# A change to a kernel

A Trainium2 kernel in raw Bass. Each change is traced through the code before it is run; then its result is given, and at the end why.

## The inputs

From the reference program:

~~~python
kernel_name = 'mk_seq_preln_d1_jaxref_r8_81d390'
~~~

The reference program's inputs, by name, type and shape:

~~~text
L0_attn_x: float32 [16, 256, 128]
L0_attn_Wq: float32 [128, 128]
L0_attn_Wk: float32 [128, 128]
L0_attn_Wv: float32 [128, 128]
L0_attn_Wo: float32 [128, 128]
L0_ffn_Wg: float32 [128, 8]
L0_ffn_W1: float32 [8, 128, 512]
L0_ffn_b1: float32 [8, 512]
L0_ffn_W2: float32 [8, 512, 128]
L0_ffn_b2: float32 [8, 128]
L0_ffn_Ws1: float32 [128, 512]
L0_ffn_bs1: float32 [512]
L0_ffn_Ws2: float32 [512, 128]
L0_ffn_bs2: float32 [128]
~~~

## The kernel

This version passes the check below. Parts that the changes do not touch are left out, as marked.

~~~python
from contextlib import ExitStack
import numpy as np
import concourse.bass as bass
from concourse import mybir
F32 = mybir.dt.float32
BF16 = mybir.dt.bfloat16
I32 = mybir.dt.int32
U32 = mybir.dt.uint32
ALU = mybir.AluOpType
ACT = mybir.ActivationFunctionType
AX = mybir.AxisListType
P = 128
B, S, E = 16, 256, 128
H = 16
D = E // H
QT = S // P
NT = B * QT
G = 4
HG = H // G
UNITS = H // 2
ROWS = 32
NE, F = 8, 512
FC = F // P
SHARED = NE
TOPK = 2
# ... lines 26 to 28 left out
TT = 256
TQ = TT // P
# ... lines 31 to 34 left out
XW = E + 1
# ... lines 36 to 40 left out
REC_L, REC_W2, REC_B1, REC_B2, REC = F // 2, F, 2 * F, 2 * F + FC, 2 * F + FC + E
# ... lines 42 to 73 left out
def wait(eng, sem, value):
    if isinstance(value, int) and value <= 0:
        return
    eng.wait_ge(sem, value)
def wait_apart(eng, passed, *waits):
    for sem, value in waits:
# ... lines 80 to 94 left out
def block_kernel(nc, x, Wq, Wk, Wv, Wo, Wg, W1, b1, W2, b2, Ws1, bs1, Ws2, bs2, consts, out):
    ctx = ExitStack()
    with ctx:
        def sb(name, shape, dt=F32):
            return ctx.enter_context(nc.sbuf_tensor(name, shape, dt))
        def sem(name):
            return ctx.enter_context(nc.semaphore(name))
        dq = [nc.dram_tensor(f"dq{i}", [H, ROWS, S], BF16, kind="Internal").ap() for i in range(2)]
        dk = [nc.dram_tensor(f"dk{i}", [H, ROWS, S], BF16, kind="Internal").ap() for i in range(2)]
        xrows = nc.dram_tensor("xrows", [XROWS, XW], F32, kind="Internal").ap()
        orows = nc.dram_tensor("orows", [OROWS, E], F32, kind="Internal").ap()
        xs = sb("xs", [P, NT + 2, E])
        cst = sb("cst", [P, NCONST])
        records = sb("records", [P, NE + 1, REC])
# ... lines 109 to 112 left out
        pad_row = sb("pad_row", [P, XW])
        starts = sb("starts", [P, TILES + XB], I32)
        experts = sb("experts", [P, TILES + XB], I32)
        def con(name, rows=P):
            o, w = COL[name]
            return cst[0:rows, o:o + w]
        phase1 = ExitStack()
        def sb1(name, shape, dt=F32):
            return phase1.enter_context(nc.sbuf_tensor(name, shape, dt))
        wraw = sb1("wraw", [P, 4, E])
        wqT, wkT, wvT = sb1("wqT", [P, E]), sb1("wkT", [P, E]), sb1("wvT", [P, E])
        woT = sb1("woT", [P, E])
        wg = sb1("wg", [P, NE])
        b1r = sb1("b1r", [(NE + 1) * FC, P])
        b2r = sb1("b2r", [1, (NE + 1) * E])
        ones_f = sb1("ones_f", [1, P])
        ident_b, tri_b, ones_b = sb1("ident_b", [P, P], BF16), sb1("tri_b", [P, P], BF16), sb1("ones_b", [P, P], BF16)
        fill = sb1("fill", [P, 2, G, S], BF16)
        st1 = sb1("st1", [P, NT, 6])
        mv1 = sb1("mv1", [P, NT, 2])
        ve1, y1, t1 = sb1("ve1", [P, NT]), sb1("y1", [P, NT + 2]), sb1("t1", [P, NT])
# ... lines 134 to 151 stand in the diff
        st2, mv2 = sb1("st2", [P, QT, 6]), sb1("mv2", [P, QT, 2])
        ve2, y2, t2, nmr2 = sb1("ve2", [P, QT]), sb1("y2", [P, QT]), sb1("t2", [P, QT]), sb1("nmr2", [P, QT])
        xrow = [sb1(f"xrow{i}", [P, QT, TOPK, XW]) for i in range(2)]
        idrun = sb1("idrun", [P, QT * TOPK])
        x2nT = sb1("x2nT", [P, S])
        lg, v8 = sb1("lg", [P, QT, NE]), sb1("v8", [P, QT, 8])
# ... lines 158 to 160 left out
        taken = sb1("taken", [P, QT, NE], BF16)
        taken_sum = sb1("taken_sum", [P, NE], BF16)
        place = sb1("place", [P, QT, NE])
# ... lines 164 to 174 stand in the diff
            wo_ps x2_r x2c y0_r n2c xrow_r x2keep id_r idc x2t_ps x2nT_r xkeep rt_ps lg_r rtc v8_r keep_r taken_r pos_ps pos_r posc slot_r
# ... lines 176 to 190 stand in the diff
                iteration(i, i % 2)
            with eng.Fori(6, B - 2, 2) as i:
# ... lines 193 to 196 left out
        with nc.Block() as block:
            @block.sync
            def _(sp):
# ... lines 200 to 202 left out
                for n in range(4):
                    sp.dma_start(xs[:, 8 * n:8 * n + 8, :], x.rearrange("b (q p) e -> p (b q) e", p=P)[:, 8 * n:8 * n + 8, :]).then_inc(s["x_in"], 16)
                sp.dma_start(wg[:, :], Wg).then_inc(s["w_in"], 16)
                sp.dma_start(b1r[0:NE * FC, :], b1.rearrange("e (f p) -> (e f) p", p=P)).then_inc(s["b_in"], 16)
                sp.dma_start(b1r[NE * FC:, :], bs1.rearrange("(f p) -> f p", p=P)).then_inc(s["b_in"], 16)
                sp.dma_start(b2r[:, 0:NE * E], b2.rearrange("(o e) h -> o (e h)", o=1)).then_inc(s["b_in"], 16)
                sp.dma_start(b2r[:, NE * E:], bs2.rearrange("(o h) -> o h", o=1)).then_inc(s["b_in"], 16)
                sp.wait_ge(s["fill_r"], 3)
                for i in range(2):
                    sp.dma_start(dq[i].rearrange("(g j) r t -> (j r) g t", g=G), fill[:, 0, :, :]).then_inc(s["fill_out"], 16)
# ... lines 213 to 219 stand in the diff
                sp.dma_start(w1f[:, 0:NE, :], W1.rearrange("e h f -> h e f")).then_inc(s["w1_in"], 16)
                sp.dma_start(w1f[:, NE, :], Ws1).then_inc(s["w1_in"], 16)
                w2v = records[:, :, REC_W2:REC_B1].rearrange("p e (f h) -> p e f h", f=FC)
                for e in range(NE):
# ... lines 224 to 230 stand in the diff
                        sp.wait_ge(s["ka_zero"], 1)
                    for j in range(HG):
                        sp.dma_start(ka[par][ROWS * j:ROWS * (j + 1), at, j, :], dk[par].rearrange("(g j) r t -> j r g t", g=G)[j][:, at, :]).then_inc(s_ld[half], 16)
                def iteration(i, par):
                    nxt = 1 - par
                    if has(i, -1):
# ... lines 237 to 260 stand in the diff
            @block.gpsimd
            def _(pool):
                nc.gpsimd.memset(fill[:, 0, :, :], 0.0).then_inc(s["fill_r"], 1)
                nc.gpsimd.memset(fill[:, 1, :, :], 1.0).then_inc(s["fill_r"], 1)
                nc.gpsimd.memset(pad_row[:, 0:E], 0.0)
                nc.gpsimd.memset(pad_row[:, E:].bitcast(I32), SKIP).then_inc(s["fill_r"], 1)
# ... lines 267 to 269 left out
                for i in range(2):
                    nc.gpsimd.memset(vx[i][:, :, :, :], 0.0).then_inc(s["init_r"], 1)
# ... lines 272 to 275 left out
                def layer_norm_in(b, par):
                    if isinstance(b, int) and b == 0:
                        pool.wait_ge(s["ln1"], 1)
                    wait(pool, s["xt_ps"], b)
# ... lines 280 to 282 left out
                    nc.gpsimd.tensor_tensor(xn[:, :, :], xn[:, :, :], nmr1[:, at].unsqueeze(2).to_broadcast([P, QT, E]), ALU.add).then_inc(s["xn_r"], 1)
# ... lines 284 to 300 left out
                def keep_columns(b):
# ... lines 302 to 304 left out
                    nc.gpsimd.tensor_copy(x2nT_all[:, bass.ds(S * b, S)], x2nT[:, :]).then_inc(s["xkeep"], 1)
                def scatter(b, par):
                    pool.wait_ge(s["v8_r"], b + 1)
                    nc.gpsimd.tensor_copy(logits[:, bass.ds(QT * b, QT), :], lg[:, :, :])
                    nc.gpsimd.tensor_copy(top8[:, bass.ds(QT * b, QT), :], v8[:, :, :]).then_inc(s["keep_r"], 1)
# ... lines 310 to 322 left out
                def iteration(i, par):
                    nxt = 1 - par
# ... lines 325 to 337 left out
            def _(act):
                def iteration(i, par):
                    nxt = 1 - par
                    for u in range(UNITS):
# ... lines 342 to 367 stand in the diff
                            wait(act, s["ott_ps"], G * (b - 1) + g + 1)
                            nc.scalar.activation(oT[:, g, :], ps_pv[:, 0:S], ACT.Copy).then_inc(s["ot_r"], 1)
# ... lines 370 to 396 stand in the diff
            @block.tensor
            def _(pe):
# ... lines 399 to 402 left out
                nc.tensor.matmul(ps_s1[0][:, 1, 0:E], wraw[:, 2, :], con("ident"), start=True, stop=True)
                nc.tensor.matmul(ps_s1[0][:, 1, E:2 * E], wraw[:, 3, :], con("ident"), start=True, stop=True).then_inc(s["set_ps"], 1)
                pe.wait_ge(s["b_in"], 64)
                nb = (NE + 1) * FC
                nc.tensor.transpose(ps_pv[:, 0:nb], b1r[:, :], con("ident", nb)[:, 0:nb]).then_inc(s["set_ps"], 1)
# ... lines 408 to 443 stand in the diff
                    if u == 5 and has(i, 3):
# ... lines 445 to 511 stand in the diff
                            if u % 4 == 0:
                                pe.wait_ge(s_ld[u // 4], LOADS * (i + 1))
                            j = 2 * (u % 2)
                            for q in range(QT):
                                wait(pe, s["max_r"], QT * (UNITS * i + u - 1) + q + 1)
                                nc.tensor.matmul(ps_s1[q][:, :, :], qa[par][:, g, q * P:(q + 1) * P], ka[par][:, g, j:j + 2, :],
                                                 start=True, stop=True).then_inc(s["s1_ps"], 1)
                        step_a(i, par, u)
                        b, k, lag = pass2_at(i, u)
# ... lines 521 to 540 stand in the diff
                                    last = nc.tensor.matmul(ps_pv[ROWS * j:ROWS * (j + 1), 0:S], vx[bp][:, q, HG * g + j, :], probs[g % 2][:, j, q, :],
                                                            start=q == 0, stop=q == QT - 1, tile_position=(0, ROWS * j))
                            last.then_inc(s["pv_ps"], 1)
# ... lines 544 to 551 stand in the diff
                nc.vector.tensor_copy(ident_b[:, :], con("ident"))
                nc.vector.tensor_copy(tri_b[:, :], con("tri"))
                nc.vector.memset(ones_b[:, :], 1.0)
                nc.vector.memset(taken_sum[:, :], 0.0)
                nc.vector.tensor_copy(idrun[:, :], con("ids")).then_inc(s["tsum_r"], 1)
                dve.wait_ge(s["w_in"], 16 * 5)
                nc.vector.memset(ones_f[:, :], 1.0).then_inc(s["ones_r"], 1)
# ... lines 559 to 577 left out
                nc.vector.tensor_scalar(nmr1[:, 0:NT], t1[:, :], -1.0, None, ALU.mult).then_inc(s["ln1"], 1)
                dve.wait_ge(s["set_ps"], 3)
                nc.vector.tensor_copy(wqT[:, :], ps_s1[0][:, 0, 0:E])
                nc.vector.tensor_copy(wkT[:, :], ps_s1[0][:, 0, E:])
# ... lines 582 to 602 stand in the diff
                    for q in range(QT):
                        last = nc.vector.bn_stats(st2[:, q, :], x2[:, q, :])
                    c(last)
                    for q in range(QT):
                        last = nc.vector.bn_aggr(mv2[:, q, :], st2[:, q, :])
                    c(last)
                    c(nc.vector.tensor_scalar(ve2[:, :], mv2[:, :, 1], EPS, None, ALU.add))
                    c(nc.vector.tensor_scalar(t2[:, :].bitcast(I32), ve2[:, :].bitcast(I32), 1, None, ALU.logical_shift_right))
                    nc.vector.tensor_scalar(y2[:, :].bitcast(I32), t2[:, :].bitcast(I32), -1.0, MAGIC, ALU.mult, ALU.add).then_inc(s["y0_r"], 1)
                    wait(dve, s["scat"], 16 * QT * TOPK * (b - 1))
                    nc.vector.tensor_copy(xrow[par][:, :, :, E:].bitcast(I32).rearrange("p q k o -> p (q k) o"), idrun[:, :].unsqueeze(2)).then_inc(s["id_r"], 1)
                    nc.vector.tensor_scalar(idrun[:, :], idrun[:, :], float(TOPK * S), None, ALU.add).then_inc(s["idc"], 1)
                    dve.wait_ge(s["idc"], b + 1)
# ... lines 616 to 622 stand in the diff
                    last.then_inc(s["v8_r"], 1)
                    wait_apart(dve, s["passed"], (s["v8_r"], b + 1))
# ... lines 625 to 630 left out
                    c(nc.vector.tensor_tensor(onehot[:, :, :, :].rearrange("p q k e -> p (q k) e"), con("iota8").unsqueeze(1).to_broadcast([P, n, NE]),
                                              idxf[:, :, :].rearrange("p q k -> p (q k)").unsqueeze(2).to_broadcast([P, n, NE]), ALU.is_equal))
# ... lines 633 to 639 stand in the diff
                    c(nc.vector.tensor_tensor(placed[:, :, :, :], onehot[:, :, :, :], place[:, :, :].unsqueeze(2).to_broadcast([P, QT, TOPK, NE]), ALU.mult))
                    c(nc.vector.tensor_reduce(slotf[:, :], placed[:, :, :, :].rearrange("p q k e -> p (q k) e"), AX.X, ALU.add))
                    wait(dve, s["scat"], 16 * QT * TOPK * (b - 1))
                    nc.vector.tensor_copy(slot[par][:, :], slotf[:, :]).then_inc(s["slot_r"], 1)
                    c(nc.vector.tensor_tensor(taken_sum[:, :], taken_sum[:, :], taken[:, 0, :], ALU.add))
                    c.done()
                    nc.vector.tensor_tensor(taken_sum[:, :], taken_sum[:, :], taken[:, 1, :], ALU.add).then_inc(s["tsum_r"], 1)
                def iteration(i, par):
                    for u in range(UNITS):
                        if has(i, 0):
                            if u == 0:
                                wait(dve, s["m_r"], i)
# ... lines 652 to 662 stand in the diff
                            normalise(i - 2, 2)
                        if u == 3 and has(i, 3):
                            route(i - 3)
                        if u == 4 and has(i, 2):
# ... lines 667 to 692 stand in the diff
    full = sb("full", [P, NE, NS])
    ntile, tbase, total = sb("ntile", [P, NE]), sb("tbase", [P, NE]), sb("total", [P, 1])
# ... lines 695 to 706 left out
    el = sb("el", [P, NT, NE + 1])
    esum, wt = sb("esum", [P, NT]), sb("wt", [P, 2, NT])
# ... lines 709 to 717 stand in the diff
    s_og, s_fin = ([sem(f"f_{n}{j}") for j in range(2)] for n in ("og", "fin"))
    NCH = NT // CH
    ROUNDS = TILES // XB
    with nc.Block() as block:
        @block.sync
        def _(sp):
            def fetch(r, j):
                wait_apart(sp, passed, (s_out[j], 16 * TQ * r))
                row = sp.value_load(starts[0:1, bass.ds(r * XB + j, 1)], min_val=0, max_val=XROWS - TT)
                sp.dma_start(xg[j][:, :, :], xrows[bass.ds(row, TT), :].rearrange("(q p) w -> p q w", p=P)).then_inc(s_in[j], 16)
            sp.wait_ge(list_r, 1)
            sp.wait_ge(pads_out, 16 * NE * TQ)
# ... lines 730 to 734 left out
            for j in range(XB):
                sp.wait_ge(s_out[j], 16 * TQ * ROUNDS)
# ... lines 737 to 750 left out
        def _(pe):
            def turn(r, j):
                t = r * XB + j
                pe.wait_ge(s_in[j], 16 * (r + 1))
                wait(pe, s["xlo_r"], t + NS - 1)
# ... lines 756 to 793 left out
            def step(r, j):
# ... lines 795 to 810 left out
        def _(act):
            act.wait_ge(s["wt_d"], 1)
            nc.scalar.activation(el[:, :, :], dl[:, :, :], ACT.Exp).then_inc(s["wt_e"], 1)
            def silu(n, m, w):
                act.wait_ge(s["h_ps"], n + 1)
                wait(act, s["y_ps"], n - 1)
# ... lines 817 to 828 left out
        def _(dve):
            def parts(n, m, src):
                wait(dve, s["h_ps"], n - XT + 1)
                nc.vector.tensor_copy(xT[m][:, 0, :], src).then_inc(s["xhi_r"], 1)
                dve.wait_ge(s["xhi_r"], n + 1)
                nc.vector.tensor_tensor(xT[m][:, 1, :], src, xT[m][:, 0, :], ALU.subtract).then_inc(s["xlo_r"], 1)
            def shared_parts(n, m):
                parts(n, m, x2nT_all[:, bass.ds(n * TT, TT)])
            def shared_out(n, par):
                dve.wait_ge(s["y_ps"], n + 1)
                wait(dve, s["ysh_r"], 2 * n)
                nc.vector.tensor_tensor(ysh[:, :, :], ps_y[par], records[:, SHARED:SHARED + 1, REC_B2:].to_broadcast([P, TQ, E]), ALU.add).then_inc(s["y_r"], 1)
                dve.wait_ge(s["y_r"], n + 1)
                at = bass.ds(n * TQ, TQ)
                nc.vector.scalar_tensor_tensor(xs[:, at, :], ysh[:, :, :], SHARED_SCALE, xs[:, at, :], ALU.mult, ALU.add).then_inc(s["ysh_r"], 2)
            for n in range(3):
                shared_parts(n, n)
            nc.vector.tensor_tensor(dl[:, :, 0:NE], logits[:, 0:NT, :], top8[:, 0:NT, 0:1].to_broadcast([P, NT, NE]), ALU.subtract)
# ... lines 847 to 853 stand in the diff
            c(nc.vector.tensor_tensor(full[:, :, :], cnt[:, :].unsqueeze(2).to_broadcast([P, NE, NS]), con("steps").unsqueeze(1).to_broadcast([P, NE, NS]), ALU.is_gt))
            c(nc.vector.tensor_reduce(ntile[:, :], full[:, :, :], AX.X, ALU.add))
            c(nc.vector.tensor_tensor(low[:, :, :], con("lower").rearrange("p (a b) -> p a b", b=NE), ntile[:, :].unsqueeze(1).to_broadcast([P, NE, NE]), ALU.mult))
# ... lines 857 to 881 left out
            def routed_parts(t, j):
                e = dve.value_load(experts[0:1, bass.ds(t, 1)], min_val=0, max_val=NE - 1)
                wait(dve, s["y_r"], t + NS - XT + 1)
                nc.vector.tensor_copy(rec[j % XT][:, :], records[:, bass.ds(e, 1), :].rearrange("p o w -> p (o w)")).then_inc(s["rec_r"], 1)
                dve.wait_ge(s["xt_ps"], t + 1)
                parts(t + NS, j % XT, ps_t[j % 2][:, 0:TT])
            def bias(r, j):
                t = r * XB + j
                dve.wait_ge(s["y_ps"], t + NS + 1)
                wait(dve, s_out[j], 16 * TQ * r)
                nc.vector.tensor_tensor(yb[j][:, :, :], ps_y[j % 2], rec[j % XT][:, REC_B2:].unsqueeze(1).to_broadcast([P, TQ, E]), ALU.add).then_inc(s["y_r"], 1)
# ... lines 893 to 904 left out
            def step(r, j):
# ... lines 906 to 968 left out
~~~

## The check

Each version is built for the chip and then run in the instruction-level simulator with its race detector on. The run must end, and the outputs must be finite and agree with the reference within bounds. A version can fail by a data race, a semaphore race, a deadlock, NaN or inf, wrong values, a read of memory that it has not written, or a refusal by the build. The simulator fills memory that was never written with NaN and refuses most reads of bytes that still belong to an earlier tile. The race detector takes semaphore waits and drains, with what follows from them, as order. Queue order serves between TensorE's matmuls and transposes, except in the row-tile case below; on another engine it does not order a compute instruction's write after an earlier compute instruction's read, whatever the distance. It also counts as data races, when nothing orders them, two engines on one PSUM bank and 32-partition quadrant, reads included; two matmuls from different row tiles of one tiling mode into one bank and quadrant; and two Pool instructions in which different Q7 cores both read or both write the same 16 partitions, the cores being counted from each operand's start partition. A wait on an engine's compute instruction covers its earlier compute instructions. Most reads of SBUF or PSUM bytes last written under another tensor's name are refused, padding included.

## Change 1, to the kernel above

~~~diff
--- before.py
+++ after.py
@@ -134,18 +134,19 @@
         nmr1 = sb1("nmr1", [P, NT + 2])
         xn = sb1("xn", [P, QT, E])
         xnT = [sb1(f"xnT{i}", [P, S]) for i in range(2)]
-        qk_hi, qk_lo = sb1("qk_hi", [P, 2, S], BF16), sb1("qk_lo", [P, 2, S], BF16)
+        qk_parts = sb1("qk_parts", [P, 6, S], BF16)
+        qk_hi, qk_hi2, qk_lo = qk_parts[:, 0:5:4, :], qk_parts[:, 1:6:4, :], qk_parts[:, 2:4, :]
         qk_sq = sb1("qk_sq", [P, 2, S])
         var_hi, var_lo = sb1("var_hi", [H, 2, S], BF16), sb1("var_lo", [H, 2, S], BF16)
         qa = [sb1(f"qa{i}", [P, G, S], BF16) for i in range(2)]
         ka = [sb1(f"ka{i}", [P, G, HG, S], BF16) for i in range(2)]
         vx = [sb1(f"vx{i}", [P, QT, H, ROWS]) for i in range(2)]
         negmax = sb1("negmax", [P, QT, H])
-        m_parts = sb1("m_parts", [P, QT, 2, H], BF16)
-        mT = sb1("mT", [2 * H, S], BF16)
+        m_parts = sb1("m_parts", [P, QT, G, 2, HG], BF16)
+        mT = sb1("mT", [2 * HG, G, S], BF16)
         probs = [sb1(f"probs{i}", [P, HG, QT, S]) for i in range(2)]
         oT = sb1("oT", [P, G, S])
-        rden = sb1("rden", [P, QT, HG])
+        rden = sb1("rden", [P, G, QT, HG])
         on = sb1("on", [P, QT, E])
         onT = sb1("onT", [P, S])
         x2 = sb1("x2", [P, QT, E])
@@ -164,11 +165,12 @@
         placed = sb1("placed", [P, QT, TOPK, NE])
         slotf = sb1("slotf", [P, QT * TOPK])
         slot = [sb1(f"slot{i}", [P, QT * TOPK], I32) for i in range(2)]
-        ps_s1 = [ctx.enter_context(nc.psum_tensor(f"ps_s1{q}", [P, 2, S], F32)) for q in range(QT)]
-        ps_st = [ctx.enter_context(nc.psum_tensor(f"ps_st{i}", [P, 2, QT, S], F32)) for i in range(2)]
-        ps_pv = ctx.enter_context(nc.psum_tensor("ps_pv", [P, 512], F32))
-        ps_mi = ctx.enter_context(nc.psum_tensor("ps_mi", [P, 512], F32))
-        ps_mib = ps_mi[:, :].bitcast(BF16)
+        ps = ctx.enter_context(nc.psum_tensor("ps", [P, 8, 512], F32))
+        ps_s1 = [ps[:, q, :].rearrange("p (a t) -> p a t", a=2) for q in range(QT)]
+        ps_st = [ps[:, 2 + a, :] for a in range(2)]
+        ps_pv = ps[:, 4, :]
+        STEPS = "VAR MT OTT1 OTT2 X2T RT OTT3 V POS T ONT QK WO OTT0".split()
+        mi = {n: ps[:, 5 + k % 3, :] for k, n in enumerate(STEPS)}
         names = """x_in c_in w_in b_in w1_in w2_in fill_out set_ps set_r vx_init ka_zero fill_r init_r ln1 ln1c ones_r
             xn_r xnc xt_ps xnT_r qk_ps qk_hi_r sq_r qk_lo_r var_ps var_hi_r var_lo_r rows_out
             max_r m_r mc mt_ps mt_r mrow_in s1_ps st_ps exp_r pv_ps ot_r ott_ps rd_r on_r ont_ps onT_r v_ps v_r
@@ -176,15 +178,15 @@
             tsum_r scat cnt_ps pads_out split_r passed""".split()
         s = {n: sem("s_" + n) for n in names}
         s_ld = [sem(f"s_ld{half}") for half in range(2)]
-        LOADS = 16 * (1 + HG)
+        LOADS, ROWS_OUT, MROWS = 16 * (1 + HG), 16 * 6, 16 * 2
         FIRST, LAST = -2, B + 3
         def has(i, lag):
             return 0 <= i - lag < B if isinstance(i, int) else True
         def pass2_at(i, u):
-            return (i - 1, u - 3, 1) if u >= 3 else (i - 2, u + 5, 2)
+            return (i - 1, u - 2, 1) if u >= 2 else (i - 2, u + 6, 2)
         def pv_at(i, u):
-            k = (u - 4) % UNITS
-            b, lag = (i - 1, 1) if u >= 4 else (i - 2, 2)
+            k = (u - 3) % UNITS
+            b, lag = (i - 1, 1) if u >= 3 else (i - 2, 2)
             return b, (k // 2 if k % 2 else None), lag
         def run(eng, iteration):
             for i in range(FIRST, 6):
@@ -213,7 +215,7 @@
                     sp.dma_start(dk[i].rearrange("(g j) r t -> (j r) g t", g=G), fill[:, 0, :, :]).then_inc(s["fill_out"], 16)
                 sp.wait_ge(s["fill_out"], 64)
                 for i in range(2):
-                    sp.dma_start(dk[i][:, 27:29, :], fill[0:2 * H, 1, 0, :]).then_inc(s["fill_out"], 16)
+                    sp.dma_start(dk[i][:, 3 * D + 3:3 * D + 5, :], fill[0:2 * H, 1, 0, :]).then_inc(s["fill_out"], 16)
                 for q in range(TQ):
                     sp.dma_start(xrows[DUMMY + q * P:DUMMY + (q + 1) * P, :], pad_row[:, :]).then_inc(s["fill_out"], 16)
                 sp.wait_ge(s["fill_out"], 64 + 16 * (2 + TQ))
@@ -224,7 +226,7 @@
                     sp.dma_start(w2v[:, e, :, :], W2[e].rearrange("(f p) h -> p f h", p=P)).then_inc(s["w2_in"], 16)
                 sp.dma_start(w2v[:, NE, :, :], Ws2.rearrange("(f p) h -> p f h", p=P)).then_inc(s["w2_in"], 16)
                 def load(b, par, half):
-                    wait(sp, s["st_ps"], UNITS * (b - 2) + 4 * half + 4)
+                    wait(sp, s["st_ps"], H * (b - 2) + 8 * half + 8)
                     at = slice(2 * half, 2 * half + 2)
                     sp.dma_start(qa[par][:, at, :], dq[par].rearrange("(g j) r t -> (j r) g t", g=G)[:, at, :]).then_inc(s_ld[half], 16)
                     if isinstance(b, int) and b == 0 and half == 0:
@@ -237,24 +239,23 @@
                         b = i + 1
                         wait_apart(sp, s["passed"], *((s_ld[half], LOADS * (b - 1)) for half in range(2)))
                         sp.wait_ge(s["qk_lo_r"], b + 1)
-                        for side, dram, parts in ((0, dq, (qk_hi, qk_hi, qk_lo)), (1, dk, (qk_hi, qk_lo, qk_hi))):
-                            for n, part in enumerate(parts):
-                                sp.dma_start(dram[nxt][:, 9 * n:9 * n + D, :], part[:, side, :]).then_inc(s["rows_out"], 16)
+                        for side, dram in ((0, dq), (1, dk)):
+                            sp.dma_start(dram[nxt][:, 0:3 * D, :].rearrange("h (d n) t -> h d (n t)", n=3),
+                                         qk_parts[:, 3 * side:3 * side + 3, :].rearrange("p n t -> p (n t)")).then_inc(s["rows_out"], 16)
                     if has(i, 1):
                         sp.wait_ge(s["mt_r"], i)
                         for c in range(2):
-                            for g in range(G):
-                                r = c * H + g * HG
-                                sp.dma_start(qa[nxt][27 + c::ROWS, g, :], mT[r:r + HG, :]).then_inc(s["mrow_in"], 16)
+                            sp.dma_start(qa[nxt][3 * D + 3 + c::ROWS, :, :], mT[HG * c:HG * (c + 1), :, :]).then_inc(s["mrow_in"], 16)
                     if has(i, -1):
                         sp.wait_ge(s["var_lo_r"], b + 1)
-                        for side, dram, parts in ((0, dq, (var_hi, var_hi, var_lo)), (1, dk, (var_hi, var_lo, var_hi))):
-                            for n, part in enumerate(parts):
-                                sp.dma_start(dram[nxt][:, 9 * n + D, :], part[:, side, :]).then_inc(s["rows_out"], 16)
+                        for side, dram, hi, lo in ((0, dq, 0, 2), (1, dk, 1, 0)):
+                            rows = dram[nxt][:, 3 * D:3 * D + 3, :]
+                            sp.dma_start(rows[:, hi:hi + 2, :], var_hi[:, side, :].unsqueeze(1).to_broadcast([H, 2, S])).then_inc(s["rows_out"], 16)
+                            sp.dma_start(rows[:, lo, :], var_lo[:, side, :]).then_inc(s["rows_out"], 16)
                     if has(i, 0):
                         load(i, par, 1)
                     if has(i, -1):
-                        sp.wait_ge(s["rows_out"], 16 * 12 * (i + 2))
+                        sp.wait_ge(s["rows_out"], ROWS_OUT * (i + 2))
                         load(i + 1, nxt, 0)
                 run(sp, iteration)
                 sp.wait_ge(s["w2_in"], 16 * (NE + 1))
@@ -342,26 +343,27 @@
                         if u == 0 and has(i, -1):
                             b = i + 1
                             act.wait_ge(s["var_ps"], b + 1)
-                            wait(act, s["rows_out"], 16 * 12 * b)
-                            nc.scalar.activation(var_hi[:, :, :], ps_mi[0:H, :].rearrange("p (a t) -> p a t", a=2), ACT.Copy).then_inc(s["var_hi_r"], 1)
+                            wait(act, s["rows_out"], ROWS_OUT * b)
+                            nc.scalar.activation(var_hi[:, :, :], mi["VAR"][0:H, :].rearrange("p (a t) -> p a t", a=2), ACT.Copy).then_inc(s["var_hi_r"], 1)
                         if u == 3 and has(i, 3):
                             b = i - 3
                             act.wait_ge(s["x2t_ps"], b + 1)
                             wait(act, s["rt_ps"], b)
                             wait(act, s["xkeep"], b)
-                            nc.scalar.activation(x2nT[:, :], ps_mi[:, 0:S], ACT.Copy).then_inc(s["x2nT_r"], 1)
+                            nc.scalar.activation(x2nT[:, :], mi["X2T"][:, 0:S], ACT.Copy).then_inc(s["x2nT_r"], 1)
                         if u == 6 and has(i, 2):
                             b = i - 2
                             act.wait_ge(s["ont_ps"], b + 1)
                             wait(act, s["wo_ps"], b)
-                            nc.scalar.activation(onT[:, :], ps_mi[:, 0:S], ACT.Copy).then_inc(s["onT_r"], 1)
+                            nc.scalar.activation(onT[:, :], mi["ONT"][:, 0:S], ACT.Copy).then_inc(s["onT_r"], 1)
                         b, k, lag = pass2_at(i, u)
                         if has(i, lag):
-                            g, a = k // 2, 2 * (k % 2)
-                            act.wait_ge(s["st_ps"], UNITS * b + k + 1)
-                            wait(act, s["pv_ps"], G * b + g - 1)
-                            nc.scalar.activation(probs[g % 2][:, a:a + 2, :, :].rearrange("p a q t -> p (a q t)"),
-                                                 ps_st[k % 2][:, :, :, :].rearrange("p a q t -> p (a q t)"), ACT.Exp).then_inc(s["exp_r"], 1)
+                            g = k // 2
+                            for a in range(2):
+                                act.wait_ge(s["st_ps"], H * b + 2 * k + a + 1)
+                                if a == 0:
+                                    wait(act, s["pv_ps"], G * b + g - 1)
+                                nc.scalar.activation(probs[g % 2][:, 2 * (k % 2) + a, :, :].rearrange("p q t -> p (q t)"), ps_st[a], ACT.Exp).then_inc(s["exp_r"], 1)
                         b, g, lag = pv_at(i, u)
                         if g is not None and has(i, lag):
                             act.wait_ge(s["pv_ps"], G * b + g + 1)
@@ -370,27 +372,27 @@
                         if u == 0 and has(i, 1):
                             b = i - 1
                             act.wait_ge(s["mt_ps"], b + 1)
-                            wait(act, s["mrow_in"], 16 * 2 * G * b)
-                            nc.scalar.activation(mT[:, :], ps_mib[0:2 * H, 0:S], ACT.Copy).then_inc(s["mt_r"], 1)
+                            wait(act, s["mrow_in"], MROWS * b)
+                            nc.scalar.activation(mT[:, :, :].rearrange("p g t -> p (g t)"), mi["MT"].bitcast(BF16)[0:2 * HG, :], ACT.Copy).then_inc(s["mt_r"], 1)
                         if u == 4 and has(i, 0):
                             act.wait_ge(s["v_ps"], i + 1)
                             wait(act, s["pv_ps"], G * (i - 1))
                             if isinstance(i, int) and i == 0:
                                 act.wait_ge(s["vx_init"], 1)
                             for q in range(QT):
-                                last = nc.scalar.activation(vx[par][:, q, :, 0:D], ps_mi[:, q * E:(q + 1) * E].rearrange("p (h d) -> p h d", d=D), ACT.Copy)
+                                last = nc.scalar.activation(vx[par][:, q, :, 0:D], mi["V"][:, q * E:(q + 1) * E].rearrange("p (h d) -> p h d", d=D), ACT.Copy)
                             last.then_inc(s["v_r"], 1)
                         if u == 5 and has(i, -2):
                             b = i + 2
                             act.wait_ge(s["xt_ps"], b + 1)
                             wait(act, s["v_ps"], b - 1)
-                            nc.scalar.activation(xnT[par][:, :], ps_mi[:, 0:S], ACT.Copy).then_inc(s["xnT_r"], 1)
+                            nc.scalar.activation(xnT[par][:, :], mi["T"][:, 0:S], ACT.Copy).then_inc(s["xnT_r"], 1)
                         if u == 6 and has(i, -2):
                             b = i + 2
                             act.wait_ge(s["qk_ps"], b + 1)
-                            wait(act, s["rows_out"], 16 * 12 * b)
-                            src = ps_mi[:, :].rearrange("p (a t) -> p a t", a=2)
-                            nc.scalar.activation(qk_hi[:, :, :], src, ACT.Copy).then_inc(s["qk_hi_r"], 1)
+                            wait(act, s["rows_out"], ROWS_OUT * b)
+                            src = mi["QK"].rearrange("p (a t) -> p a t", a=2)
+                            nc.scalar.activation(qk_hi, src, ACT.Copy).then_inc(s["qk_hi_r"], 1)
                             wait(act, s["var_ps"], b)
                             nc.scalar.activation(qk_sq[:, :, :], src, ACT.Square).then_inc(s["sq_r"], 1)
                 run(act, iteration)
@@ -408,36 +410,37 @@
                 pe.wait_ge(s["ones_r"], 1)
                 for a in range(3):
                     n = min(512, (NE + 1) * E - 512 * a)
-                    dst = (ps_st[0][:, 0, :, :], ps_st[0][:, 1, :, :], ps_st[1][:, 0, :, :])[a].rearrange("p q t -> p (q t)")[:, 0:n]
-                    last = nc.tensor.matmul(dst, ones_f[:, :], b2r[:, 512 * a:512 * a + n], start=True, stop=True)
+                    last = nc.tensor.matmul(ps[:, 5 + a, 0:n], ones_f[:, :], b2r[:, 512 * a:512 * a + n], start=True, stop=True)
                 last.then_inc(s["set_ps"], 1)
                 pe.wait_ge(s["set_r"], 1)
-                prev = [None]
-                def misc(sem_name, value):
-                    if prev[0] is not None:
-                        pe.wait_ge(s[prev[0][0]], prev[0][1])
-                    prev[0] = (sem_name, value)
+                prev = [None] * 3
+                def misc(step, sem_name, value):
+                    k = STEPS.index(step) % 3
+                    if prev[k] is not None:
+                        pe.wait_ge(s[prev[k][0]], prev[k][1])
+                    prev[k] = (sem_name, value)
+                    return mi[step]
                 def heads_out(b, g):
                     pe.wait_ge(s["ot_r"], G * b + g + 1)
-                    misc("on_r", G * b + g + 1)
+                    bank = misc(f"OTT{g}", "on_r", G * b + g + 1)
                     for q in range(QT):
-                        last = nc.tensor.transpose(ps_mi[:, q * P:(q + 1) * P], oT[:, g, q * P:(q + 1) * P], con("ident"))
+                        last = nc.tensor.transpose(bank[:, q * P:(q + 1) * P], oT[:, g, q * P:(q + 1) * P], con("ident"))
                     last.then_inc(s["ott_ps"], 1)
                 def step_a(i, par, u):
                     if u == 0 and has(i, -1):
                         b = i + 1
                         pe.wait_ge(s["sq_r"], b + 1)
-                        misc("var_lo_r", b + 1)
-                        nc.tensor.matmul(ps_mi[0:H, 0:S], con("ind_q"), qk_sq[:, 0, :], start=True, stop=True)
-                        nc.tensor.matmul(ps_mi[0:H, S:2 * S], con("ind_k"), qk_sq[:, 1, :], start=True, stop=True).then_inc(s["var_ps"], 1)
+                        bank = misc("VAR", "var_lo_r", b + 1)
+                        nc.tensor.matmul(bank[0:H, 0:S], con("ind_q"), qk_sq[:, 0, :], start=True, stop=True)
+                        nc.tensor.matmul(bank[0:H, S:2 * S], con("ind_k"), qk_sq[:, 1, :], start=True, stop=True).then_inc(s["var_ps"], 1)
                     if u == 1 and has(i, 2):
                         heads_out(i - 2, 1)
                     if u == 3 and has(i, 3):
                         b = i - 3
                         pe.wait_ge(s["xrow_r"], b + 1)
-                        misc("x2nT_r", b + 1)
+                        bank = misc("X2T", "x2nT_r", b + 1)
                         for q in range(QT):
-                            last = nc.tensor.transpose(ps_mi[:, q * P:(q + 1) * P], xrow[1 - par][:, q, 0, 0:E], con("ident"))
+                            last = nc.tensor.transpose(bank[:, q * P:(q + 1) * P], xrow[1 - par][:, q, 0, 0:E], con("ident"))
                         last.then_inc(s["x2t_ps"], 1)
                     if u == 4 and has(i, 2):
                         heads_out(i - 2, 3)
@@ -445,67 +448,69 @@
                         b = i - 3
                         pe.wait_ge(s["taken_r"], b + 1)
                         pe.wait_ge(s["tsum_r"], b + 1)
-                        misc("pos_r", b + 1)
-                        nc.tensor.matmul(ps_mi[:, 0:NE], tri_b[:, :], taken[:, 0, :], start=True, stop=False)
-                        nc.tensor.matmul(ps_mi[:, 0:NE], ones_b[:, :], taken_sum[:, :], start=False, stop=True)
-                        nc.tensor.matmul(ps_mi[:, NE:2 * NE], tri_b[:, :], taken[:, 1, :], start=True, stop=False)
-                        nc.tensor.matmul(ps_mi[:, NE:2 * NE], ones_b[:, :], taken[:, 0, :], start=False, stop=False)
-                        nc.tensor.matmul(ps_mi[:, NE:2 * NE], ones_b[:, :], taken_sum[:, :], start=False, stop=True).then_inc(s["pos_ps"], 1)
+                        bank = misc("POS", "pos_r", b + 1)
+                        nc.tensor.matmul(bank[:, 0:NE], tri_b[:, :], taken[:, 0, :], start=True, stop=False)
+                        nc.tensor.matmul(bank[:, 0:NE], ones_b[:, :], taken_sum[:, :], start=False, stop=True)
+                        nc.tensor.matmul(bank[:, NE:2 * NE], tri_b[:, :], taken[:, 1, :], start=True, stop=False)
+                        nc.tensor.matmul(bank[:, NE:2 * NE], ones_b[:, :], taken[:, 0, :], start=False, stop=False)
+                        nc.tensor.matmul(bank[:, NE:2 * NE], ones_b[:, :], taken_sum[:, :], start=False, stop=True).then_inc(s["pos_ps"], 1)
                     if u == 6 and has(i, 2):
                         b = i - 2
                         pe.wait_ge(s["on_r"], G * (b + 1))
-                        misc("onT_r", b + 1)
+                        bank = misc("ONT", "onT_r", b + 1)
                         for q in range(QT):
-                            last = nc.tensor.transpose(ps_mi[:, q * P:(q + 1) * P], on[:, q, :], con("ident"))
+                            last = nc.tensor.transpose(bank[:, q * P:(q + 1) * P], on[:, q, :], con("ident"))
                         last.then_inc(s["ont_ps"], 1)
                     if u == 7 and has(i, 2):
                         b = i - 2
                         pe.wait_ge(s["onT_r"], b + 1)
-                        misc("x2_r", b + 1)
+                        bank = misc("WO", "x2_r", b + 1)
                         for q in range(QT):
-                            last = nc.tensor.matmul(ps_mi[:, q * E:(q + 1) * E], onT[:, q * P:(q + 1) * P], woT[:, :], start=True, stop=True)
+                            last = nc.tensor.matmul(bank[:, q * E:(q + 1) * E], onT[:, q * P:(q + 1) * P], woT[:, :], start=True, stop=True)
                         last.then_inc(s["wo_ps"], 1)
                 def step_b(i, par, u):
                     if u == 0 and has(i, 1):
                         b = i - 1
                         pe.wait_ge(s["m_r"], b + 1)
-                        misc("mt_r", b + 1)
-                        for q in range(QT):
-                            last = nc.tensor.transpose(ps_mib[0:2 * H, q * P:(q + 1) * P], m_parts[:, q, :, :].rearrange("p c h -> p (c h)"), ident_b[:, :])
+                        bank = misc("MT", "mt_r", b + 1)
+                        for g in range(G):
+                            for q in range(QT):
+                                last = nc.tensor.transpose(bank.bitcast(BF16)[0:2 * HG, g * S + q * P:g * S + (q + 1) * P],
+                                                           m_parts[:, q, g, :, :].rearrange("p c j -> p (c j)"), ident_b[:, :])
                         last.then_inc(s["mt_ps"], 1)
                     if u == 2 and has(i, 2):
                         heads_out(i - 2, 2)
                     if u == 3 and has(i, 3):
                         b = i - 3
                         pe.wait_ge(s["x2nT_r"], b + 1)
-                        misc("lg_r", b + 1)
+                        bank = misc("RT", "lg_r", b + 1)
                         for q in range(QT):
-                            last = nc.tensor.matmul(ps_mi[:, q * NE:(q + 1) * NE], x2nT[:, q * P:(q + 1) * P], wg[:, :], start=True, stop=True)
+                            last = nc.tensor.matmul(bank[:, q * NE:(q + 1) * NE], x2nT[:, q * P:(q + 1) * P], wg[:, :], start=True, stop=True)
                         last.then_inc(s["rt_ps"], 1)
                     if u == 4 and has(i, 0):
                         pe.wait_ge(s["xnT_r"], i + 1)
-                        misc("v_r", i + 1)
+                        bank = misc("V", "v_r", i + 1)
                         for q in range(QT):
-                            last = nc.tensor.matmul(ps_mi[:, q * E:(q + 1) * E], xnT[par][:, q * P:(q + 1) * P], wvT[:, :], start=True, stop=True)
+                            last = nc.tensor.matmul(bank[:, q * E:(q + 1) * E], xnT[par][:, q * P:(q + 1) * P], wvT[:, :], start=True, stop=True)
                         last.then_inc(s["v_ps"], 1)
                     if u == 5 and has(i, -2):
                         b = i + 2
                         pe.wait_ge(s["xn_r"], b + 1)
-                        misc("xnT_r", b + 1)
+                        bank = misc("T", "xnT_r", b + 1)
                         for q in range(QT):
-                            last = nc.tensor.transpose(ps_mi[:, q * P:(q + 1) * P], xn[:, q, :], con("ident"))
+                            last = nc.tensor.transpose(bank[:, q * P:(q + 1) * P], xn[:, q, :], con("ident"))
                         last.then_inc(s["xt_ps"], 1)
                     if u == 6 and has(i, -2):
                         b = i + 2
                         pe.wait_ge(s["xnT_r"], b + 1)
-                        misc("qk_lo_r", b + 1)
-                        nc.tensor.matmul(ps_mi[:, 0:S], wqT[:, :], xnT[par][:, :], start=True, stop=True)
-                        nc.tensor.matmul(ps_mi[:, S:2 * S], wkT[:, :], xnT[par][:, :], start=True, stop=True).then_inc(s["qk_ps"], 1)
+                        bank = misc("QK", "qk_lo_r", b + 1)
+                        nc.tensor.matmul(bank[:, 0:S], wqT[:, :], xnT[par][:, :], start=True, stop=True)
+                        nc.tensor.matmul(bank[:, S:2 * S], wkT[:, :], xnT[par][:, :], start=True, stop=True).then_inc(s["qk_ps"], 1)
                     if u == 7 and has(i, 1):
                         heads_out(i - 1, 0)
                 def iteration(i, par):
-                    if not isinstance(i, int) or has(i, 2):
-                        prev[0] = ("on_r", (i - 2) * G + 1)
+                    if not isinstance(i, int) or i >= 6:
+                        prev[:] = ("x2_r", i - 2), ("on_r", (i - 2) * G + 1), ("qk_lo_r", i + 2 if not isinstance(i, int) else min(i + 2, B))
                     for u in range(UNITS):
                         if has(i, 0):
                             g = u // 2
@@ -521,20 +526,20 @@
                         if has(i, lag):
                             bp = (par + lag) % 2
                             if k == 0:
-                                pe.wait_ge(s["mrow_in"], 16 * 2 * G * (b + 1))
-                            wait(pe, s["exp_r"], UNITS * b + k - 1)
-                            for q in range(QT):
-                                for a in range(2):
-                                    h = 2 * k + a
-                                    g, j = h // HG, h % HG
-                                    last = nc.tensor.matmul(ps_st[k % 2][:, a, q, :], ka[bp][:, g, j, q * P:(q + 1) * P], qa[bp][:, g, :], start=True, stop=True)
-                            last.then_inc(s["st_ps"], 1)
+                                pe.wait_ge(s["mrow_in"], MROWS * (b + 1))
+                            for a in range(2):
+                                h = 2 * k + a
+                                g, j = h // HG, h % HG
+                                wait(pe, s["exp_r"], H * b + h - 1)
+                                for q in range(QT):
+                                    last = nc.tensor.matmul(ps_st[a][:, q * S:(q + 1) * S], ka[bp][:, g, j, q * P:(q + 1) * P], qa[bp][:, g, :], start=True, stop=True)
+                                last.then_inc(s["st_ps"], 1)
                         b, g, lag = pv_at(i, u)
                         if g is not None and has(i, lag):
                             bp = (par + lag) % 2
                             if g == 0:
                                 pe.wait_ge(s["v_r"], b + 1)
-                            pe.wait_ge(s["exp_r"], UNITS * b + 2 * g + 2)
+                            pe.wait_ge(s["exp_r"], H * b + HG * (g + 1))
                             wait(pe, s["ot_r"], G * b + g)
                             for q in range(QT):
                                 for j in range(HG):
@@ -544,8 +549,7 @@
                         step_b(i, par, u)
                 run(pe, iteration)
                 pe.wait_ge(s["tsum_r"], B + 1)
-                misc("", 0)
-                nc.tensor.matmul(ps_mi[:, 0:NE], ones_b[:, :], taken_sum[:, :], start=True, stop=True).then_inc(s["cnt_ps"], 1)
+                nc.tensor.matmul(misc("VAR", "", 0)[:, 0:NE], ones_b[:, :], taken_sum[:, :], start=True, stop=True).then_inc(s["cnt_ps"], 1)
             @block.vector
             def _(dve):
                 dve.wait_ge(s["c_in"], 16)
@@ -582,21 +586,21 @@
                 nc.vector.tensor_copy(wvT[:, :], ps_s1[0][:, 1, 0:E])
                 nc.vector.tensor_copy(woT[:, :], ps_s1[0][:, 1, E:])
                 nc.vector.tensor_copy(records[:, :, REC_B1:REC_B2], ps_pv[:, 0:(NE + 1) * FC].rearrange("p (e f) -> p e f", f=FC))
-                nc.vector.tensor_copy(records[:, 0:NE, REC_B2:], ps_st[0][:, :, :, :].rearrange("p a q t -> p (a q t)").rearrange("p (e h) -> p e h", h=E))
-                nc.vector.tensor_copy(records[:, NE, REC_B2:], ps_st[1][:, 0, 0, 0:E]).then_inc(s["set_r"], 1)
+                nc.vector.tensor_copy(records[:, 0:NE, REC_B2:], ps[:, 5:7, :].rearrange("p a (e h) -> p (a e) h", h=E))
+                nc.vector.tensor_copy(records[:, NE, REC_B2:], ps[:, 7, 0:E]).then_inc(s["set_r"], 1)
                 def normalise(b, g):
                     dve.wait_ge(s["ott_ps"], G * b + g + 1)
-                    sums = ps_mi[:, 0:S].rearrange("p (q j r) -> p q j r", q=QT, r=ROWS)
-                    nc.vector.reciprocal(rden[:, :, :].unsqueeze(3), sums[:, :, :, D:D + 1]).then_inc(s["rd_r"], 1)
+                    sums = mi[f"OTT{g}"][:, 0:S].rearrange("p (q j r) -> p q j r", q=QT, r=ROWS)
+                    nc.vector.reciprocal(rden[:, g, :, :].unsqueeze(3), sums[:, :, :, D:D + 1]).then_inc(s["rd_r"], 1)
                     dve.wait_ge(s["rd_r"], G * b + g + 1)
                     if g == 0:
                         wait(dve, s["ont_ps"], b)
                     nc.vector.tensor_tensor(on[:, :, HG * D * g:HG * D * (g + 1)].rearrange("p q (j d) -> p q j d", d=D), sums[:, :, :, 0:D],
-                                            rden[:, :, :].unsqueeze(3).to_broadcast([P, QT, HG, D]), ALU.mult).then_inc(s["on_r"], 1)
+                                            rden[:, g, :, :].unsqueeze(3).to_broadcast([P, QT, HG, D]), ALU.mult).then_inc(s["on_r"], 1)
                 def residual(b):
                     dve.wait_ge(s["wo_ps"], b + 1)
                     wait(dve, s["x2keep"], b)
-                    nc.vector.tensor_tensor(x2[:, :, :], ps_mi[:, 0:QT * E].rearrange("p (q e) -> p q e", q=QT), xs[:, bass.ds(QT * b, QT), :], ALU.add).then_inc(s["x2_r"], 1)
+                    nc.vector.tensor_tensor(x2[:, :, :], mi["WO"][:, 0:QT * E].rearrange("p (q e) -> p q e", q=QT), xs[:, bass.ds(QT * b, QT), :], ALU.add).then_inc(s["x2_r"], 1)
                 def statistics(b, par):
                     dve.wait_ge(s["x2_r"], b + 1)
                     c = Chain(dve, s["x2c"], 4, b, s["passed"])
@@ -616,7 +620,7 @@
                 def route(b):
                     dve.wait_ge(s["rt_ps"], b + 1)
                     wait(dve, s["keep_r"], b)
-                    nc.vector.tensor_copy(lg[:, :, :], ps_mi[:, 0:QT * NE].rearrange("p (q e) -> p q e", q=QT)).then_inc(s["lg_r"], 1)
+                    nc.vector.tensor_copy(lg[:, :, :], mi["RT"][:, 0:QT * NE].rearrange("p (q e) -> p q e", q=QT)).then_inc(s["lg_r"], 1)
                     wait_apart(dve, s["passed"], (s["lg_r"], b + 1))
                     for q in range(QT):
                         last = nc.vector.max(v8[:, q, :], lg[:, q, :])
@@ -633,7 +637,7 @@
                     nc.vector.tensor_tensor(taken[:, :, :], onehot[:, :, 0, :], onehot[:, :, 1, :], ALU.add).then_inc(s["taken_r"], 1)
                 def places(b, par):
                     dve.wait_ge(s["pos_ps"], b + 1)
-                    nc.vector.tensor_tensor(place[:, :, :], ps_mi[:, 0:QT * NE].rearrange("p (q e) -> p q e", q=QT),
+                    nc.vector.tensor_tensor(place[:, :, :], mi["POS"][:, 0:QT * NE].rearrange("p (q e) -> p q e", q=QT),
                                             con("region").unsqueeze(1).to_broadcast([P, QT, NE]), ALU.add).then_inc(s["pos_r"], 1)
                     dve.wait_ge(s["pos_r"], b + 1)
                     c = Chain(dve, s["posc"], 3, b)
@@ -652,11 +656,9 @@
                             for q in range(QT):
                                 dve.wait_ge(s["s1_ps"], QT * (UNITS * i + u) + q + 1)
                                 nc.vector.tensor_reduce(negmax[:, q, 2 * u:2 * u + 2], ps_s1[q][:, :, :], AX.X, ALU.max, negate=True).then_inc(s["max_r"], 1)
-                        if u == 0 and has(i, -1):
+                        if u == 1 and has(i, -1):
                             dve.wait_ge(s["var_hi_r"], i + 2)
-                            nc.vector.tensor_tensor(var_lo[:, :, :], ps_mi[0:H, :].rearrange("p (a t) -> p a t", a=2), var_hi[:, :, :], ALU.subtract).then_inc(s["var_lo_r"], 1)
-                        if u == 0 and has(i, 3):
-                            statistics(i - 3, 1 - par)
+                            nc.vector.tensor_tensor(var_lo[:, :, :], mi["VAR"][0:H, :].rearrange("p (a t) -> p a t", a=2), var_hi[:, :, :], ALU.subtract).then_inc(s["var_lo_r"], 1)
                         if u == 1 and has(i, 2):
                             normalise(i - 2, 1)
                         if u == 2 and has(i, 2):
@@ -667,26 +669,30 @@
                             normalise(i - 2, 3)
                         if u == 5 and has(i, 3):
                             places(i - 3, 1 - par)
-                        if u == 6 and has(i, -2):
-                            dve.wait_ge(s["sq_r"], i + 3)
-                            nc.vector.tensor_tensor(qk_lo[:, :, :], ps_mi[:, :].rearrange("p (a t) -> p a t", a=2), qk_hi[:, :, :], ALU.subtract).then_inc(s["qk_lo_r"], 1)
-                        if u == 7 and has(i, 2):
-                            residual(i - 2)
-                        if u == 7 and has(i, 1):
-                            normalise(i - 1, 0)
                     if has(i, 0):
                         wait(dve, s["mt_ps"], i)
                         dve.wait_ge(s["max_r"], (i + 1) * UNITS * QT)
                         c = Chain(dve, s["mc"], 1, i)
-                        c(nc.vector.tensor_copy(m_parts[:, :, 0, :], negmax[:, :, :]))
-                        nc.vector.tensor_tensor(m_parts[:, :, 1, :], negmax[:, :, :], m_parts[:, :, 0, :], ALU.subtract).then_inc(s["m_r"], 1)
+                        neg = negmax[:, :, :].rearrange("p q (g j) -> p q g j", g=G)
+                        c(nc.vector.tensor_copy(m_parts[:, :, :, 0, :], neg))
+                        nc.vector.tensor_tensor(m_parts[:, :, :, 1, :], neg, m_parts[:, :, :, 0, :], ALU.subtract).then_inc(s["m_r"], 1)
+                    if has(i, 2):
+                        residual(i - 2)
+                    if has(i, 1):
+                        normalise(i - 1, 0)
+                    if has(i, -2):
+                        dve.wait_ge(s["sq_r"], i + 3)
+                        nc.vector.tensor_copy(qk_hi2, qk_hi)
+                        nc.vector.tensor_tensor(qk_lo, mi["QK"].rearrange("p (a t) -> p a t", a=2), qk_hi, ALU.subtract).then_inc(s["qk_lo_r"], 1)
+                    if has(i, 2):
+                        statistics(i - 2, par)
                 run(dve, iteration)
         phase1.close()
         experts_phase(nc, ctx, sb, sem, locals())
 def experts_phase(nc, ctx, sb, sem, v):
     xs, records, x2nT_all, logits, top8 = (v[n] for n in ("xs", "records", "x2nT_all", "logits", "top8"))
     starts, experts, xrows, orows, out = (v[n] for n in ("starts", "experts", "xrows", "orows", "out"))
-    con, ps_pv, ps_mi, ps_s1, ps_st, pad_row = (v[n] for n in ("con", "ps_pv", "ps_mi", "ps_s1", "ps_st", "pad_row"))
+    con, ps, pad_row = (v[n] for n in ("con", "ps", "pad_row"))
     passed, pads_out, cnt_ps = (v["s"][n] for n in ("passed", "pads_out", "cnt_ps"))
     ident = con("ident")
     cnt = sb("cnt", [P, NE])
@@ -709,9 +715,9 @@
     CH = 4
     og = [sb(f"og{i}", [P, CH, TOPK, E]) for i in range(2)]
     ob = [sb(f"ob{i}", [P, CH, E]) for i in range(2)]
-    ps_t = [ps_pv, ps_mi]
-    ps_h = [ps_st[i][:, :, :, :].rearrange("p a q t -> p (a q) t") for i in range(2)]
-    ps_y = [ps_s1[i][:, 0, :].rearrange("p (q e) -> p q e", q=TQ) for i in range(2)]
+    ps_h = [ps[:, 2 * i:2 * i + 2, :].rearrange("p b (f t) -> p (b f) t", f=FC // 2) for i in range(2)]
+    ps_t = [ps[:, 4 + i, :] for i in range(2)]
+    ps_y = [ps[:, 6 + i, 0:TQ * E].rearrange("p (q e) -> p q e", q=TQ) for i in range(2)]
     list_r = sem("f_list_r")
     s = {n: sem("f_" + n) for n in "xt_ps listc pad_i_r rec_r xhi_r xlo_r h_ps h_r y_ps y_r ysh_r wt_d wt_e wtc o_c o_r".split()}
     s_in, s_out = ([sem(f"f_{n}{j}") for j in range(XB)] for n in ("in", "out"))
@@ -847,7 +853,7 @@
             nc.vector.tensor_tensor(dl[:, :, NE:], top8[:, 0:NT, 1:2], top8[:, 0:NT, 0:1], ALU.subtract).then_inc(s["wt_d"], 1)
             dve.wait_ge(cnt_ps, 1)
             c = Chain(dve, s["listc"], 19, 0)
-            c(nc.vector.tensor_copy(cnt[:, :], ps_mi[:, 0:NE]))
+            c(nc.vector.tensor_copy(cnt[:, :], v["mi"]["VAR"][:, 0:NE]))
             c(nc.vector.tensor_tensor(pad_end[:, :], cnt[:, :], con("region"), ALU.add))
             c(nc.vector.tensor_tensor(padf[:, :, :], pad_end[:, :].unsqueeze(1).to_broadcast([P, TQ, NE]), con("part").unsqueeze(2).to_broadcast([P, TQ, NE]), ALU.add))
             nc.vector.tensor_copy(padi[:, :], padf[:, :, :].rearrange("p q e -> p (q e)")).then_inc(s["pad_i_r"], 1)
~~~

### Trace

1. Hunks, in diff order:
   - `qk_parts`, with `qk_hi`, `qk_hi2` and `qk_lo` as views; `m_parts` and `mT` regrouped by g; `rden` gains a g axis.
   - One PSUM tensor `ps` of 8 banks: `ps_s1` 0-1, `ps_st` 2-3, `ps_pv` 4, and `mi` steps in 5-7.
   - `LOADS, ROWS_OUT, MROWS`; `pass2_at` and `pv_at` run one unit earlier.
   - SP: ones rows, load waits in heads, merged row DMAs, `mrow_in` 2 per block.
   - ACT: `mi[...]` sources, Exp per head, mT copy.
   - PE: setup in banks 5-7, `misc` with three `prev` entries, `prev[:]` reset at `i >= 6`, ST per head.
   - DVE: records sources, `normalise`, `var_lo` at u=1, tail of the iteration reordered, `statistics(i - 2, par)`.
   - Experts phase: `ps` slices, `cnt` from `mi["VAR"]`.

2. Do the row layouts agree? `0:5:4` gives 0,4; `1:6:4` gives 1,5; `2:4` gives 2,3. The q side is hi,hi,lo and the k side is lo,hi,hi, so products are hi·lo, hi·hi and lo·hi. Each side fills rows 0..23. Variance rows for dq are 24,25 hi and 26 lo; for dk, 25,26 hi and 24 lo. Ones sit at 27:29, where m parts also pair. DMA counts are 2 + 4 = 6 per block, equal to `ROWS_OUT`. Closed.

3. Is `qk_hi2` written over a DMA still reading it? ACT waits `rows_out` at 96·b before `qk_hi`, and DVE waits `sq_r` b+1 behind it. The DVE copy and subtract both read `qk_hi`, which ACT finished before `sq_r`. Closed.

4. Are the m parts legal? Each transpose takes [128, 8] bf16 to 8 partitions x 128 columns; g*S + q*P reaches 1024 bf16, one 2 KiB bank. They are whole pairs on 4-byte starts, as the Trainium skill's PSUM page requires of narrow transposes. mT slices of 4 partitions go to qa partitions 27,59,91,123 and 28,60,92,124; 2 DMAs x 16 equal `MROWS`.

5. ST and PV: h alternates banks 2 and 3, and waits `exp_r` at 16b+h-1, the Exp of h-2. PV g waits 16b+4(g+1), four heads. PV g=0 comes at u=4, after k=0 and k=1 at u=2,3. `load` half 0 waits 16(b-2)+8 and half 1 waits 16(b-2)+16, both covering the heads being overwritten. Closed.

6. Setup: banks 5,6,7 hold 512, 512 and 128 columns; DVE reads them before `set_r`, and PE waits `set_r`. The moved `statistics(i-2, par)` writes xrow[b%2], and PE reads `xrow[1 - par]` at i=b+3, the same buffer. DVE waits `x2_r` inside it. Closed.

7. Bank rotation by index mod 3:
   - bank 5: VAR, OTT2, OTT3, T, WO
   - bank 6: MT, X2T, V, ONT, OTT0
   - bank 7: OTT1, RT, POS, QK
   PE issues in this order. In a full iteration the last users are WO, OTT0 and QK. Do the reset values fit at i=6? WO ran for b=3, so `x2_r` is 4 = i-2. OTT0 ran for b=4, so `on_r` is 17 = 4·4+1. QK ran for b=7, so `qk_lo_r` is 8 = i+2. A middle i=10 gives 8, 33 and 12, also right.

8. The reset also runs on integer tail iterations. QK has `has(i, -2)`, so it last runs at i=13. At i=14 the last bank 7 user is POS for b=11, while at i=15 `prev[2]` becomes `("qk_lo_r", 16)`. Does that lose `pos_r`? At i=15, u=0, PE waits `max_r` at 2·(120-1)+1 = 239. DVE makes that after `places(11)` in iteration 14, and a wait covers earlier instructions. Closed for i=15.

9. At i=16 the last bank 7 user was POS b=12. Before OTT1 at u=1, `step_b` at u=0 waits `m_r` 16 for MT b=15; DVE signals it at the end of iteration 15, after `places(12)`. Closed for i=16.

10. At i=17 the last bank 7 user was POS b=13, issued at i=16, u=5. DVE reads it at i=16, u=5: `place[...]`, `mi["POS"][:, 0:QT * NE]`, incrementing `pos_r` to 14. OTT1 for b=15 runs at i=17, u=1, and `misc` waits `qk_lo_r` 16, reached in iteration 13. Which other PE waits lie between?
   - i=16, u=6: ONT waits `on_r` 60, from `normalise(14,3)` at u=4, before `places`; bank 6 waits `x2nT_r`.
   - i=16, u=7: WO waits `onT_r` 15 and bank 5's `on_r` 60; OTT0 waits `ot_r` 61 and `onT_r`.
   - i=17, u=0: VAR, S1 and MT are absent, since `has(17,1)` is false. ST waits `exp_r` and PV g=2 waits `exp_r` and `ot_r`.
   - i=17, u=1: `ot_r` 62.

11. Could ACT carry the order? ACT in iteration 16 after u=5 copies onT behind `ont_ps` and `wo_ps`, and runs Exp and oT behind `st_ps` and `pv_ps`, all PE signals. Its next `xkeep` wait is at i=17, u=3, too late. Nothing leads from `places(13)` to OTT1. PE writes bank 7, columns 0:256, over the bytes 0:16 DVE reads, in the same quadrants. The old single `prev` chain would have kept such an entry. This is an unordered read and write of one bank.

12. A further fault: at i=18, `prev[1]` becomes `("on_r", 65)`. `on_r` rises once per `normalise`, 16·4 = 64 in all, and OTT0 did not run at i=17. X2T for b=15 is index 4, bank 6, at i=18, u=3, so PE waits for 65 for ever. The iteration must occur, since block 15 needs lag 3. It is a certain hang, one iteration after the race.

13. At i=18, RT in bank 7 would lack `pos_r` 15, but X2T's `xrow_r` 16 follows DVE's work after `places(14)`. Experts phase: `ps_h` banks 2-5 and `ps_t` banks 4-5 would overlap in bank 4 if `ps_h[1]` reached it; it is `2:4` and `4:6`, for i=0 giving `0:2` and i=1 giving `2:4`. So banks 0-3, then 4-5, then 6-7. Closed.

14. Forecast: two faults come from the forced `prev[:]` in the tail. The missing order on bank 7 at i=17 is a race whatever the timing, since no semaphore path exists, and it is met before PE reaches the unreachable wait at i=18. A race report is expected first, with the hang as the alternative if reports come only at the end.

Verdict before the run: it fails with a data race (chance of passing: 3 in 100).

### Result

The version failed with a data race.

~~~text
PsumBankConflict: PSUM bank conflict (core 0): PE WRITE(ps) and the earlier DVE READ(ps) both use PSUM bank 7, partitions 0-31, and nothing orders them: the earlier instruction is DVE instruction #881 and engine PE is only synchronized with DVE instructions through #880.
Prior Instruction I-5745 : DVE TensorTensor wait:S[s_pos_ps]>=14 out=[dt.float32@place_set:[[16, 128], [1, 16]]] in=[dt.float32@ps_set+3584:[[4096, 128], [1, 16]], dt.float32@cst_set+552:[[686, 128], [0, 2], [1, 8]]] op=AluOpType.add  update:S[s_pos_r]++1
Current Instruction I-4359 :  PE Matmult wait:S[s_qk_lo_r]>=16 out=[dt.float32@ps_set+3584:[[4096, 128], [1, 128]]] in=[dt.float32@cst_set:[[686, 128], [1, 128]], dt.float32@oT_set+256:[[1024, 128], [1, 128]]] start_tensor_calc=True stop_tensor_calc=True is_transpose=True tile_size=(128, 128) tile_position=(0, 0) 
~~~

## Trying a fix

Steps 10 and 11 found this: `OTT1` (PE I-4359) waits `s_qk_lo_r` 16 instead of `pos_r` 14, leaving DVE I-5745, #881, unordered in bank 7. Resetting `prev` only for register iterations and at `B - 2` also cures step 12's wait for 65.

~~~diff
--- before.py
+++ after.py
@@ -510,5 +510,5 @@
                         heads_out(i - 1, 0)
                 def iteration(i, par):
-                    if not isinstance(i, int) or i >= 6:
+                    if not isinstance(i, int) or i == B - 2:
                         prev[:] = ("x2_r", i - 2), ("on_r", (i - 2) * G + 1), ("qk_lo_r", i + 2 if not isinstance(i, int) else min(i + 2, B))
                     for u in range(UNITS):
~~~

At 14 the reset gives `x2_r` 12, `on_r` 49 and `qk_lo_r` 16, the last users from 13. Later entries carry over: `pos_r` 14 reaches `OTT1` at 17, and `X2T` at 18 waits `onT_r` 16, which is reachable. The final count matmul waits `x2_r` 16. The left-out tail of `run` likely starts at `B - 2`; that guess, and the experts phase's new banks, which the race kept from being judged, are the remaining risks. Chance of passing: 88 in 100.

The patched version passed the check.

The run confirms that the kernel now ends without a race, with right values, though the patched version was not run on a chip. The patch cures the fault: `misc` keeps the wait of each bank's real last user through the tail. It takes back no part of the change; `min(i + 2, B)` is merely redundant now. That the tail of `run` starts at `B - 2` was a guess at left-out lines, which the pass agrees with.

## Why change 1 failed

The check wants an order between two engines on one bank and quadrant. The Trainium skill's PSUM page says such an overlap raises `PSUM_COLLISION` and corrupts readers. A chip would be harmed if DVE lagged (not run). Before the change one chain served the one bank, and its reset, guarded by `has(i, 2)`, named OTT0, the true last user in each iteration where it ran.

The trace in hindsight. The forecast was right, and by the right cause. Steps 10 and 11 decided it.

Step 13 is false at "`ps_h` banks 2-5": `2 * i:2 * i + 2` gives banks 0-1 and 2-3, which the step itself then reaches.

Step 11's "The old single `prev` chain would have kept such an entry" holds only up to the next use of the one bank: ONT at i=16 waited `pos_r` 14. The old code then overwrote `prev[0]` too, at i=17 with `on_r` 61, the true value for OTT0.

Step 11's "the bytes 0:16 DVE reads" is wrong in its unit: `QT * NE` is 16 fp32 columns, so DVE reads columns 0:16, which are bytes 0:64 of the bank. The overlap stands.

The hang of step 12 recounts correctly (4·16+1 = 65 against 64), but the failing run stopped before it. The patched version no longer sets that entry and ran to the end.

To carry over. When a change splits one chain of pending waits into one per PSUM bank and still resets it by formula, check each bank's last user in every unrolled tail iteration, where steps drop out and the formula can name the wrong semaphore or an unreachable count. A wrong name is a race only where no other wait gives the order; in steps 8 and 9 another wait did.
